# A change to a kernel

A Trainium2 kernel in raw Bass. Each change is traced through the code before it is run; then its result is given, and at the end why.

## The inputs

The reference program's inputs, by name, type and shape:

~~~text
x: float32 [50000, 128]
src: int32 [62500]
dst: int32 [62500]
L0_gnn_W1: float32 [128, 128]
L0_gnn_b1: float32 [128]
L0_gnn_W2: float32 [128, 128]
L0_gnn_b2: float32 [128]
L1_gnn_We1: float32 [256, 128]
L1_gnn_be1: float32 [128]
L1_gnn_We2: float32 [128, 128]
L1_gnn_be2: float32 [128]
L1_gnn_Wn1: float32 [256, 128]
L1_gnn_bn1: float32 [128]
L1_gnn_Wn2: float32 [128, 128]
L1_gnn_bn2: float32 [128]
~~~

## The kernel

This version passes the check below. Parts that the changes do not touch are left out, as marked.

~~~python
from contextlib import ExitStack
import concourse.bass as bass
from concourse import mybir
F32 = mybir.dt.float32
BF16 = mybir.dt.bfloat16
I32 = mybir.dt.int32
F16 = mybir.dt.float16
ALU = mybir.AluOpType
ACT = mybir.ActivationFunctionType
P = 128
EPS = 1e-5
def gnn(nc, x, src, dst, W1, b1, W2, b2, We1, be1, We2, be2, Wn1, bn1, Wn2, bn2, out):
    N, D = x.shape
    E = src.shape[0]
    EP = 125
    ET = E // EP
    assert EP * ET == E and D == P
    B = 4
    GN = B * P
    G = -(-N // GN)
    NP = G * GN
    LASTP = (N - (G - 1) * GN) // B
    assert LASTP * B == N - (G - 1) * GN and G % 2 == 0
    TRASH = N
    with ExitStack() as ctx:
        def sb(name, shape, dt=F32):
            return ctx.enter_context(nc.sbuf_tensor(name, shape, dt))
        def ps(name, shape, dt=F32):
            return ctx.enter_context(nc.psum_tensor(name, shape, dt))
        def own(name):
            return ctx.enter_context(nc.semaphore(name))
        def table(name, cols=D):
            return nc.dram_tensor(name, [NP, cols], F32, kind="Internal").ap()
# ... lines 34 to 36 left out
        norm_tab = nc.dram_tensor("norm_tab", [P * G * B, 1], F32, kind="Internal").ap()
        deg_tab = nc.dram_tensor("deg_tab", [G * B, P], F32, kind="Internal").ap()
# ... lines 39 to 92 left out
        pD = [ps(f"pD{k}", [P, 512]) for k in range(2)]
        loaded = own("loaded"); consts = own("consts"); chain = own("chain")
        held = own("held"); held_dve = own("held_dve")
        ctx_sem = ExitStack()
        def sem(name):
            return ctx_sem.enter_context(nc.semaphore(name))
# ... lines 99 to 113 left out
        ctx_sem.close()
        def tiles(eng, body):
            body(0)
            with eng.Fori(1, ET) as t:
                body(t)
        def wait(eng, semaphore, value):
            if not (isinstance(value, int) and value <= 0):
                eng.wait_ge(semaphore, value)
        def groups(eng, body):
            body(0, 0, 0)
            body(1, 1, 0)
            with eng.Fori(1, G // 2 - 1) as i:
                body(2 * i, 0, i)
                body(2 * i + 1, 1, i)
            body(G - 2, 0, G // 2 - 1)
            body(G - 1, 1, G // 2 - 1)
        def rows_of(t, g):
            return t.rearrange("(g p i) d -> g p i d", p=P, i=B)[bass.ds(g, 1)].rearrange("g p i d -> (g p) i d")
        SLOTS = P
        HN = GN // 2
        T = 2 * G
        WIN = HN + SLOTS
        CS = 100
        CW = WIN + CS
        CL = (E - CW) // CS + 1
        KEY = 1 << 16
        win_tab = [nc.dram_tensor(f"win_tab{k}", [CL + 1, CW], I32, kind="Internal").ap() for k in range(2)]
        vpart_tab = nc.dram_tensor("vpart_tab", [6, D], BF16, kind="Internal").ap()
        deg16_tab = nc.dram_tensor("deg16_tab", [G * B, P], BF16, kind="Internal").ap()
        regular_i = sb("regular_i", [1, 4], I32)
        upper = sb("upper", [P, P])
        edge_f, loop, rank = code[0:2], code[2], code[3]
        off1 = sb("off1", [P, 1])
        check = sb("check", [P, 8])
# ... lines 148 to 176 left out
        vres = sb("vres", [1, 2, D])
        vp3 = sb("vp3", [3, 2, D], BF16)
        fcol = [sb(f"fcol{r}", [P, 4], I32) for r in range(4)]
        fx = [sb(f"fx{r}", [P, B, D]) for r in range(4)]
        fx2 = [sb(f"fx2{r}", [P, B, D]) for r in range(4)]
        fr = [sb(f"fr{r}", [P, 4, D]) for r in range(4)]
        fn = [sb(f"fn{r}", [P, 2]) for r in range(4)]
        fd = [sb(f"fd{r}", [3, GN], BF16) for r in range(4)]
        fhot = [sb(f"fhot{r}", [P, 2, HN]) for r in range(2)]
        fy = [sb(f"fy{r}", [P, B, D]) for r in range(4)]
        fe = [sb(f"fe{r}", [P, GN]) for r in range(2)]
        fs = [sb(f"fs{r}", [P, GN]) for r in range(2)]
        fm = [sb(f"fm{r}", [P, 2, D]) for r in range(2)]
        fst = [sb(f"fst{r}", [P, B, 6]) for r in range(4)]
        fmv = [sb(f"fmv{r}", [P, B, 2]) for r in range(4)]
        fsd = [sb(f"fsd{r}", [P, B]) for r in range(4)]
        frs = [sb(f"frs{r}", [P, B]) for r in range(4)]
        fnm = [sb(f"fnm{r}", [P, B]) for r in range(4)]
        ranked = own("ranked"); rank_off = own("rank_off"); win_built = own("win_built"); below_set = own("below_set")
        counted = own("counted"); first_set = own("first_set"); win_in = own("win_in"); checked = own("checked"); check_sum = own("check_sum")
        verdict_set = own("verdict_set")
        keys_set = own("keys_set"); keys_turned = own("keys_turned"); slots_set = own("slots_set")
        f_hot = own("f_hot"); f_hist = own("f_hist"); f_hp = own("f_hp"); f_in = own("f_in"); f_recip = own("f_recip"); f_norm = own("f_norm")
        f_degt = own("f_degt"); f_deg16 = own("f_deg16"); f_tabs = own("f_tabs"); f_fuse_pe = own("f_fuse_pe"); f_fuse = own("f_fuse"); f_parts = own("f_parts"); f_parts_in = own("f_parts_in")
        f_clean = own("f_clean")
        class Phase:
            def __init__(self, s):
                def four(name):
                    return [own(f"{name}_{s}_{r}") for r in range(4)]
                self.x_in = four("rows_of_group")
                self.x2_in = four("x_of_group") if s == 1 else None
                self.d_in = four("degrees_of_group") if s == 2 else None
                self.gathered = four("gathered")
                self.stored = [own(f"stored_{s}_{r}") for r in range(2)]
                self.col_set = own(f"col_set_{s}")
                self.hot_set = own(f"hot_set_{s}")
                self.summed = own(f"summed_{s}")
                self.evacuated = own(f"evacuated_{s}")
                self.mixed = own(f"mixed_{s}")
                self.scaled = own(f"scaled_{s}")
                self.rsum = own(f"rsum_{s}")
                self.radd = own(f"radd_{s}")
                self.hid = own(f"hid_{s}")
                self.hidact = own(f"hidact_{s}")
                self.outp = own(f"outp_{s}")
                self.posted = own(f"posted_{s}")
                self.rooted = own(f"rooted_{s}")
                self.inverted = own(f"inverted_{s}")
                self.result = own(f"result_{s}")
        phases = [Phase(s) for s in range(3)]
        LOADS = 2 + 8 + 2 + 4 + 2
        class At:
            def __init__(self, g, r, u):
                self.g, self.r, self.u = g, r, u
                self.b = r % 2
                self.half = 2 * u + r // 2
        def pipeline(eng, body, lead, lag):
            def fixed(j):
                def at(d):
                    g = j + d
                    return At(g, g % 4, g // 4) if 0 <= g < G else None
                return at
            def turning(i, jm):
                def at(d):
                    k = jm + d
                    return At(4 * i + k, k % 4, i + k // 4)
                return at
            for j in range(-lead, 4):
                body(fixed(j))
            with eng.Fori(1, G // 4) as i:
                for jm in range(4):
                    body(turning(i, jm))
            for j in range(4 * (G // 4), G + lag):
                body(fixed(j))
        def after(eng, semaphore, at, back=0):
            wait(eng, semaphore, at.g + (1 - back))
        def landed(eng, semaphore, at, dmas=1, back=0):
            wait(eng, semaphore[at.r], at.u * (16 * dmas) + 16 * dmas * (1 - back))
        def tables_complete(eng, s):
            for b in range(2):
                eng.wait_ge(phases[s].stored[b], 16 * (G // 2))
        def slow_sync(sp):
            sp.wait_ge(zero_set, 1)
            nz = 0
            for t in agg_tab:
                tz = t.rearrange("(c p q) d -> c p (q d)", p=P, q=3584 // D)
                for c in range(tz.shape[0]):
                    sp.dma_start(tz[c], zero[:, :]).then_inc(zeroed, 16)
                    nz += 1
            assert nz == 3 * NP * D // (P * 3584)
            sp.wait_ge(norm_ready, 2)
            sp.dma_start(norm_tab.rearrange("(p c) o -> p (c o)", p=P), nsrc[:, :]).then_inc(tabs_saved, 16)
            sp.wait_ge(deg_saved, 4)
            for c in range(4):
                m = min(P, G * B - c * P)
# ... lines 272 to 276 left out
                def load(g, b, u, s=s):
                    wait(sp, group_out[b], s * (G // 2) + u)
                    sp.dma_start(ga[b][:, :, :], rows_of(agg_tab[s], g)).then_inc(a_in[s][b], 16)
                    if s == 1:
                        if isinstance(g, int) and g == G - 1:
                            sp.dma_start(gx[b][0:LASTP, :, :], x[(G - 1) * GN:N, :].rearrange("(p i) d -> p i d", i=B)).then_inc(x_in[s][b], 16)
                        else:
                            sp.dma_start(gx[b][:, :, :], x[bass.ds(g * GN, GN), :].rearrange("(p i) d -> p i d", i=B)).then_inc(x_in[s][b], 16)
                    if s == 2:
                        sp.dma_start(gx[b][:, :, :], rows_of(x1_tab, g)).then_inc(x_in[s][b], 16)
                        sp.dma_start(gd[b][:, :], deg_tab.rearrange("(g i) p -> g (i p)", i=B)[bass.ds(g, 1), :]).then_inc(d_in[b], 16)
# ... lines 288 to 318 left out
        def slow_vector(dve, n, step):
# ... lines 320 to 327 left out
            def hots(b, t, u):
                wait(dve, hist_done, u)
                for k in range(2):
                    nc.vector.tensor_scalar(hot[b][0:EP, k, :], iota_c[0:EP, 0:P], code[2 * k][:, bass.ds(t, 1)], None, ALU.is_equal)
                    last = nc.vector.tensor_scalar(hotc[b][0:EP, k, :], iota_c[0:EP, :], code[2 * k + 1][:, bass.ds(t, 1)], None, ALU.is_equal)
                last.then_inc(hot_ready, 1)
# ... lines 334 to 341 left out
            for k, (d, r) in enumerate(((deg_out, nsrc), (deg_in, ndst))):
                step(nc.vector.tensor_scalar(rt[:, :], d[:, :], 1.0, None, ALU.max))
                inv = nc.vector.reciprocal(r[:, :], rt[:, :])
                if k == 0:
                    step(inv)
# ... lines 347 to 357 left out
            for s in range(3):
                def edges(t, s=s, n0=n[0]):
# ... lines 360 to 380 left out
                    if s == 2:
                        dve.wait_ge(edge_mlp, t + 1)
                        nc.vector.tensor_tensor(msg[:, :], pC[0][0:EP, 0:D], be1b[0:EP, :], ALU.add).then_inc(edge_act, 1)
                        dve.wait_ge(edge_act, t + 1)
                        nc.vector.tensor_scalar(msg[:, :], msg[:, :], 0.0, None, ALU.max).then_inc(msg_ready, 1)
                    dve.wait_ge(summed, t + 1 + s * ET)
                    nc.vector.tensor_copy(comb[:, :], pD[0][0:EP, 0:D]).then_inc(comb_ready, 1)
                tiles(dve, edges)
                n[0] += 4 * ET
                def bc(v, g):
                    return v[:, bass.ds(g * B, B)].rearrange("p (i o) -> p i o", o=1).to_broadcast([P, B, D])
                def bd(v):
                    return v[:, :].rearrange("p (o d) -> p o d", o=1).to_broadcast([P, B, D])
                per = {0: 3, 1: 5, 2: 4}[s]
                base = n[0]
                def post(g, b, u, s=s, per=per, base=base):
                    c = [0]
                    def link(ins):
                        c[0] += 1
                        ins.then_inc(chain, 1)
                        dve.wait_ge(chain, g * per + (base + c[0]))
                    def v3(t):
                        return t.rearrange("p (i d) -> p i d", i=B)
                    done = s * G + g
                    if s < 2:
                        dve.wait_ge(mult, done + 1)
                        link(nc.vector.tensor_tensor(y[b][:, :, :], v3(pB[b][:, :]), bc(ndst, g), ALU.mult))
                        link(nc.vector.tensor_tensor(z[b][:, :, :], y[b][:, :, :], bd(b1b if s == 0 else b2b), ALU.add))
                    if s == 0:
                        wait(dve, stored[s][b], 16 * u)
                        link(nc.vector.tensor_scalar(y[b][:, :, :], z[b][:, :, :], 0.0, None, ALU.max))
                        last = nc.vector.tensor_tensor(go[b][:, :, :], y[b][:, :, :], bc(nsrc, g), ALU.mult)
                    else:
                        dve.wait_ge(x_in[s][b], 16 * u + 16)
                        if s == 1:
                            link(nc.vector.scalar_tensor_tensor(y[b][:, :, :], z[b][:, :, :], 0.0, gx[b][:, :, :], ALU.max, ALU.add))
                        else:
                            dve.wait_ge(mult2, g + 1)
                            link(nc.vector.tensor_tensor(z[b][:, :, :], v3(pD[b][:, :]), bd(bn2b), ALU.add))
                            link(nc.vector.scalar_tensor_tensor(y[b][:, :, :], gx[b][:, :, :], 2.0, z[b][:, :, :], ALU.mult, ALU.add))
                        for i in range(B):
                            last = nc.vector.bn_stats(st[:, i, :], y[b][:, i, :])
                        link(last)
                        dve.sem_inc(held_dve, 1)
                        for i in range(B):
                            last = nc.vector.bn_aggr(mv[:, i, :], st[:, i, :])
                        last.then_inc(var_ready, 1)
                        dve.wait_ge(sd_ready, (s - 1) * G + g + 1)
                        link(nc.vector.reciprocal(rs[:, :], sd[:, :]))
                        wait(dve, stored[s][b], 16 * u)
                        for i in range(B):
                            last = nc.vector.tensor_scalar(go[b][:, i, :], y[b][:, i, :], mv[:, i, 0:1], rs[:, i:i + 1], ALU.subtract, ALU.mult)
                    assert c[0] == per
                    last.then_inc(group_out[b], 1)
                groups(dve, post)
                n[0] += per * G
        def slow_scalar(act):
            act.wait_ge(fuse_dve, 1)
# ... lines 439 to 444 left out
                    def edges(t):
                        act.wait_ge(edge_turned, t + 1)
                        nc.scalar.copy(edT[:, :, :], pB[0][:, 0:2 * EP].rearrange("p (k e) -> p k e", k=2)).then_inc(edge_copied, 1)
# ... lines 448 to 469 left out
            def hist(b, t, i, start=False, stop=False):
                pe.wait_ge(hot_ready, t + 1)
                for k in range(2):
                    last = nc.tensor.matmul(pA[k][:, 0:G * B], hot[b][0:EP, k, :], hotc[b][0:EP, k, :], start=start, stop=stop)
                return last
# ... lines 475 to 511 left out
                        m = msg[:, :]
                    nc.tensor.matmul(pD[0][0:EP, 0:D], same[:, :], m, start=True, stop=True).then_inc(summed, 1)
                tiles(pe, edges)
                def mm(g, b, u, s=s):
                    wait(pe, group_out[b], s * (G // 2) + u)
                    pe.wait_ge(a_in[s][b], 16 * u + 16)
                    if s == 2:
                        pe.wait_ge(x_in[s][b], 16 * u + 16)
                    for i in range(B):
                        last = nc.tensor.transpose(pA[b][:, i * P:(i + 1) * P], ga[b][:, i, :], ident[:, :])
                        if s == 2:
                            last = nc.tensor.transpose(pC[b][:, i * P:(i + 1) * P], gx[b][:, i, :], ident[:, :])
                    last.then_inc(turned, 1)
                    if s < 2:
                        pe.wait_ge(copied, s * G + g + 1)
                        for i in range(B):
                            last = nc.tensor.matmul(pB[b][:, i * P:(i + 1) * P], aT[b][:, i * P:(i + 1) * P],
                                                    (w1 if s == 0 else w2)[:, :], start=True, stop=True)
                        last.then_inc(mult, 1)
                    else:
                        pe.wait_ge(copied, 2 * g + (2 * G + 2))
                        nc.tensor.matmul(pB[b][:, :], wn1a[:, :], xT[b][:, :], start=True, stop=False)
                        nc.tensor.matmul(pB[b][:, :], wf[:, :], aT[b][:, :], start=False, stop=False)
                        pe.wait_ge(d_in[b], 16 * u + 16)
                        nc.tensor.matmul(pB[b][:, :], vrow[:, :], gd[b][:, :], start=False, stop=True).then_inc(mult, 1)
                        pe.wait_ge(hidden, g + 1)
                        for i in range(B):
                            last = nc.tensor.matmul(pD[b][:, i * P:(i + 1) * P], mT[b][:, i * P:(i + 1) * P], wn2[:, :], start=True, stop=True)
                        last.then_inc(mult2, 1)
                groups(pe, mm)
        def fast_sync(sp):
            sp.wait_ge(f_norm, 2)
            sp.dma_start(norm_tab.rearrange("(p c) o -> p (c o)", p=P), nsrc[:, :]).then_inc(f_tabs, 16)
            sp.wait_ge(f_deg16, 4)
            for c in range(4):
                m = min(P, G * B - c * P)
                sp.dma_start(deg16_tab[c * P:c * P + m, :], degT16[0:m, c, :]).then_inc(f_tabs, 16)
            sp.wait_ge(f_parts, 1)
            sp.dma_start(vpart_tab.rearrange("(o k) d -> o k d", o=1), vparts[:, :, :]).then_inc(f_parts_in, 16)
            sp.wait_ge(f_parts_in, 16)
            sp.dma_start(vp3[:, :, :], vpart_tab.rearrange("(k v) d -> k v d", v=2)).then_inc(f_parts_in, 16)
            for s in range(3):
                ph = phases[s]
                if s:
                    tables_complete(sp, s - 1)
                if s == 2:
                    sp.wait_ge(f_tabs, 16 * 5)
                def body(at, s=s, ph=ph):
                    g = at(0)
                    if g:
                        if s == 0:
                            after(sp, ph.hot_set, g, 4)
                        else:
                            after(sp, ph.posted, g, 4)
                            after(sp, ph.hid if s == 2 else ph.summed, g, 4)
                        sp.sem_inc(held, 1)
                        last = isinstance(g.g, int) and g.g == G - 1
                        for t, tab, arrived in ((fx, (x, hs_tab, x1_tab)[s], ph.x_in), (fx2, x, ph.x2_in)):
                            if t is fx2 and s != 1:
                                continue
                            if tab is x and last:
                                sp.dma_start(t[g.r][0:LASTP, :, :], x[(G - 1) * GN:N, :].rearrange("(p i) d -> p i d", i=B)).then_inc(arrived[g.r], 16)
                            else:
                                sp.dma_start(t[g.r][:, :, :], tab[bass.ds(g.g * GN, GN), :].rearrange("(p i) d -> p i d", i=B)).then_inc(arrived[g.r], 16)
                        if s == 2:
                            sp.dma_start(fd[g.r][:, :], deg16_tab.rearrange("(g i) p -> g (i p)", i=B)[bass.ds(g.g, 1), :].to_broadcast([3, GN])).then_inc(ph.d_in[g.r], 16)
                    g = at(-3)
                    if g:
                        after(sp, ph.result, g)
                        sp.sem_inc(held, 1)
                        if s < 2:
                            sp.dma_start((hs_tab, x1_tab)[s][bass.ds(g.g * GN, GN), :].rearrange("(p i) d -> p i d", i=B), go[g.b][:, :, :]).then_inc(ph.stored[g.b], 16)
                        elif isinstance(g.g, int) and g.g == G - 1:
                            sp.dma_start(out[(G - 1) * GN:N, :].rearrange("(p i) d -> p i d", i=B), go[g.b][0:LASTP, :, :]).then_inc(ph.stored[g.b], 16)
                        else:
                            sp.dma_start(out[bass.ds(g.g * GN, GN), :].rearrange("(p i) d -> p i d", i=B), go[g.b][:, :, :]).then_inc(ph.stored[g.b], 16)
                pipeline(sp, body, 0, 3)
            tables_complete(sp, 2)
        def fast_pool(pool):
            for r in range(4):
                nc.gpsimd.memset(fr[r][:, :, :], 0.0).then_inc(f_clean, 1)
                nc.gpsimd.memset(fn[r][:, :], 0.0).then_inc(f_clean, 1)
            pool.wait_ge(f_clean, 8)
            pool.wait_ge(slots_set, 1)
            pool.wait_ge(f_tabs, 16 * 5)
            for s in range(3):
                ph = phases[s]
                if s:
                    tables_complete(pool, s - 1)
                n_rows = 2 if s == 1 else 4
                def body(at, s=s, ph=ph, n_rows=n_rows):
                    g = at(1)
                    if g:
                        landed(pool, ph.gathered, g, n_rows, 1)
                        last = nc.gpsimd.tensor_copy(fcol[g.r][:, 0:2], sidx[:, :, bass.ds(g.g, 1)].rearrange("p h o -> p (h o)"))
                        if s != 1:
                            last = nc.gpsimd.tensor_copy(fcol[g.r][:, 2:4], (nidx, None, didx)[s][:, :, bass.ds(g.g, 1)].rearrange("p h o -> p (h o)"))
                        last.then_inc(ph.col_set, 1)
                    g = at(0)
                    if g:
                        after(pool, ph.col_set, g)
                        after(pool, ph.summed, g, 4)
                        if s == 0:
                            after(pool, ph.hot_set, g, 4)
                        pool.sem_inc(held, 1)
                        for k in range(n_rows):
                            if s == 0 and k > 1:
                                dest, tab, bound = fn[g.r][:, k - 2:k - 1], norm_tab, P * G * B - 1
                            else:
                                dest, tab, bound = fr[g.r][:, k, :], (x, hs_tab, x1_tab)[s], N - 1
                            nc.gpsimd.indirect_dma_start(out=dest, out_offset=None, in_=tab[:, :],
                                                         in_offset=bass.IndirectOffsetOnAxis(ap=fcol[g.r][:, k:k + 1], axis=0),
                                                         bounds_check=bound, oob_is_err=False).then_inc(ph.gathered[g.r], 16)
                pipeline(pool, body, 1, 0)
        def fast_vector(dve, n):
            def step(ins):
                n[0] += 1
                ins.then_inc(chain, 1)
                dve.wait_ge(chain, n[0])
            for k in range(SLOTS // 8):
                for h in range(2):
                    last = nc.vector.max(keys[0:G, h, 8 * k:8 * k + 8], wa[0:G, h, :])
                step(last)
                if k < SLOTS // 8 - 1:
# ... lines 636 to 641 left out
            def bits(dest, of, a, b, opa, opb=None):
                step(nc.vector.tensor_scalar(dest[:, :, :], of[:, :, :], a, b, opa, opb) if opb is not None
                     else nc.vector.tensor_scalar(dest[:, :, :], of[:, :, :], a, None, opa))
            SHR, SHL, AND = ALU.logical_shift_right, ALU.logical_shift_left, ALU.bitwise_and
# ... lines 646 to 660 left out
            def hots(t, b, u):
                wait(dve, f_hist, t - 1)
                nc.vector.tensor_scalar(hot[b][:, 0, :], iota_b[:, 0:P], srow[:, :, :].rearrange("p h g -> p (h g)")[:, bass.ds(t, 1)], None, ALU.is_equal)
                nc.vector.tensor_scalar(hotc[b][:, 0, :], iota_c[:, :], scol[:, :, :].rearrange("p h g -> p (h g)")[:, bass.ds(t, 1)], None, ALU.is_equal).then_inc(f_hot, 1)
            hots(0, 0, 0)
            hots(1, 1, 0)
            with dve.Fori(1, T // 2) as i:
                hots(2 * i, 0, i)
                hots(2 * i + 1, 1, i)
            for h in range(2):
                if h:
                    dve.wait_ge(f_in, 1)
                step(nc.vector.tensor_tensor(hp[:, :, :], iota_b[:, 0:64].rearrange("p (o q) -> p o q", o=1).to_broadcast([P, G, 64]),
                                             dq[:, h, :].rearrange("p (g o) -> p g o", o=1).to_broadcast([P, G, 64]), ALU.is_equal))
                nc.vector.tensor_tensor(hi[:, :, :], iota_b[:, 0:B].rearrange("p (o q) -> p o q", o=1).to_broadcast([P, G, B]),
                                        di[:, h, :].rearrange("p (g o) -> p g o", o=1).to_broadcast([P, G, B]), ALU.is_equal).then_inc(f_hp, 1)
            dve.wait_ge(f_hist, T)
            dve.wait_ge(f_in, 2)
            step(nc.vector.tensor_scalar(deg_out[:, :], pA[1][:, 0:G * B], 1.0, None, ALU.add))
            step(nc.vector.tensor_scalar(deg_in[:, :], pD[0][:, 0:G * B], 1.0, None, ALU.add))
            nc.vector.reciprocal(nsrc[:, :], deg_out[:, :])
            nc.vector.reciprocal(ndst[:, :], deg_in[:, :]).then_inc(f_recip, 1)
            dve.wait_ge(f_degt, 1)
            for c in range(4):
                m = min(P, G * B - c * P)
                nc.vector.tensor_copy(degT16[0:m, c, :], pB[0][0:m, c * P:(c + 1) * P]).then_inc(f_deg16, 1)
            dve.wait_ge(f_fuse_pe, 1)
            nc.vector.tensor_copy(we2T[:, :], pB[1][:, 0:D])
            nc.vector.tensor_tensor(wes[:, :], we1a[:, :], we1b[:, :], ALU.add).then_inc(f_fuse, 1)
            dve.wait_ge(f_fuse_pe, 2)
            nc.vector.tensor_copy(wf[:, :], pB[1][:, 128:128 + D])
            step(nc.vector.tensor_copy(vrow[:, :], pB[1][0:1, 256:256 + D]))
            for v, row in enumerate((vrow, be1r)):
                step(nc.vector.tensor_copy(vparts[:, 0 + v, :], row[:, :]))
                step(nc.vector.tensor_tensor(vres[:, 0, :], row[:, :], vparts[:, 0 + v, :], ALU.subtract))
                step(nc.vector.tensor_copy(vparts[:, 2 + v, :], vres[:, 0, :]))
                step(nc.vector.tensor_tensor(vres[:, 1, :], vres[:, 0, :], vparts[:, 2 + v, :], ALU.subtract))
                step(nc.vector.tensor_copy(vparts[:, 4 + v, :], vres[:, 1, :]))
            dve.sem_inc(f_parts, 1)
            dve.wait_ge(f_norm, 2)
            def per_group(v, g):
                return v[:, bass.ds(g.g * B, B)].rearrange("p (i o) -> p i o", o=1).to_broadcast([P, B, D])
            def bias(v):
                return v[:, :].rearrange("p (o d) -> p o d", o=1).to_broadcast([P, B, D])
            def v3(t):
                return t.rearrange("p (i d) -> p i d", i=B)
            for s in range(3):
                ph = phases[s]
                if s:
                    tables_complete(dve, s - 1)
                per = (1, 4, 4)[s]
                base = n[0]
                def hot_rows(g, s=s, ph=ph):
                    after(dve, ph.summed if s < 2 else ph.rsum, g, 2)
                    if s == 0:
                        dve.wait_ge(ph.x_in[g.r], 16 * g.u + 16)
                        nc.vector.tensor_tensor(y[g.b][:, :, :], fx[g.r][:, :, :], per_group(nsrc, g), ALU.mult)
                        landed(dve, ph.gathered, g, 4)
                    for h in range(2):
                        c = dcode[:, h, bass.ds(g.g, 1)]
                        if s == 0:
                            last = nc.vector.tensor_scalar(fhot[g.b][:, h, :], iota_b[:, :], c, fn[g.r][:, h:h + 1], ALU.is_equal, ALU.mult)
                        else:
                            last = nc.vector.tensor_scalar(fhot[g.b][:, h, :], iota_b[:, :], c, None, ALU.is_equal)
                    last.then_inc(ph.hot_set, 1)
                def link(g, k, ins, per=per, base=base):
                    ins.then_inc(chain, 1)
                    dve.wait_ge(chain, g.g * per + (base + k))
                def post(g, s=s, ph=ph, link=link):
                    if s == 0:
                        after(dve, ph.scaled, g)
                        link(g, 1, nc.vector.tensor_tensor(z[g.b][:, :, :], z[g.b][:, :, :], bias(b1b), ALU.add))
                        wait(dve, ph.stored[g.b], 16 * g.half)
                        nc.vector.scalar_tensor_tensor(go[g.b][:, :, :], z[g.b][:, :, :], 0.0, per_group(nsrc, g), ALU.max, ALU.mult).then_inc(ph.result, 1)
                        return
                    if s == 1:
                        after(dve, ph.scaled, g)
                        dve.wait_ge(ph.x2_in[g.r], 16 * g.u + 16)
                        link(g, 1, nc.vector.tensor_tensor(z[g.b][:, :, :], z[g.b][:, :, :], bias(b2b), ALU.add))
                        after(dve, ph.result, g, 4)
                        link(g, 2, nc.vector.scalar_tensor_tensor(fy[g.r][:, :, :], z[g.b][:, :, :], 0.0, fx2[g.r][:, :, :], ALU.max, ALU.add))
                    else:
                        after(dve, ph.outp, g)
                        link(g, 1, nc.vector.tensor_tensor(z[g.b][:, :, :], v3(pD[g.b][:, :]), bias(bn2b), ALU.add))
                        after(dve, ph.result, g, 4)
                        link(g, 2, nc.vector.scalar_tensor_tensor(fy[g.r][:, :, :], fx[g.r][:, :, :], 2.0, z[g.b][:, :, :], ALU.mult, ALU.add))
                    for i in range(B):
                        last = nc.vector.bn_stats(fst[g.r][:, i, :], fy[g.r][:, i, :])
                    link(g, 3, last)
                    dve.sem_inc(held_dve, 1)
                    for i in range(B):
                        last = nc.vector.bn_aggr(fmv[g.r][:, i, :], fst[g.r][:, i, :])
                    last.then_inc(ph.posted, 1)
                def invert(g, s=s, ph=ph, link=link):
                    after(dve, ph.rooted, g)
                    link(g, 4, nc.vector.reciprocal(frs[g.r][:, :], fsd[g.r][:, :]))
                    nc.vector.scalar_tensor_tensor(fnm[g.r][:, :], fmv[g.r][:, :, 0], -1.0, frs[g.r][:, :], ALU.mult, ALU.mult).then_inc(ph.inverted, 1)
                def body(at, s=s, ph=ph):
                    if s == 2 and at(0):
                        g = at(0)
                        after(dve, ph.rsum, g)
                        after(dve, ph.scaled, g)
                        after(dve, ph.hid, g, 2)
                        nc.vector.tensor_tensor(aT[g.b][:, :], pC[0][:, :], fs[g.b][:, :], ALU.add).then_inc(ph.radd, 1)
                    if at(1 if s < 2 else 2):
                        hot_rows(at(1 if s < 2 else 2))
                    if at(0 if s < 2 else -1):
                        post(at(0 if s < 2 else -1))
                    if s and at(-1 if s < 2 else -2):
                        invert(at(-1 if s < 2 else -2))
                pipeline(dve, body, 2 if s == 2 else 1, (0, 1, 2)[s])
                n[0] += per * G
        def fast_scalar(act):
            act.wait_ge(f_recip, 1)
            nc.scalar.activation(nsrc[:, :], nsrc[:, :], ACT.Sqrt).then_inc(f_norm, 1)
            nc.scalar.activation(ndst[:, :], ndst[:, :], ACT.Sqrt).then_inc(f_norm, 1)
            act.wait_ge(f_norm, 2)
            act.wait_ge(loaded, 16 * LOADS)
            for s in range(3):
                ph = phases[s]
                if s:
                    tables_complete(act, s - 1)
                def normalise(g, ph=ph):
                    after(act, ph.inverted, g)
                    wait(act, ph.stored[g.b], 16 * g.half)
                    for i in range(B):
                        last = nc.scalar.activation(go[g.b][:, i, :], fy[g.r][:, i, :], ACT.Identity,
                                                    scale=frs[g.r][:, i:i + 1], bias=fnm[g.r][:, i:i + 1])
                    last.then_inc(ph.result, 1)
                def root(g, ph=ph):
                    after(act, ph.posted, g)
                    nc.scalar.activation(fsd[g.r][:, :], fmv[g.r][:, :, 1], ACT.Sqrt, bias=eps[:, 0:1]).then_inc(ph.rooted, 1)
                def body(at, s=s, ph=ph, root=root, normalise=normalise):
                    g = at(1)
                    if g:
                        after(act, ph.summed, g)
                        if s < 2:
                            after(act, ph.mixed, g, 2)
                            nc.scalar.copy(aT[g.b][:, :], pA[g.b][:, :]).then_inc(ph.evacuated, 1)
                        else:
                            after(act, ph.hid, g, 2)
                            nc.scalar.copy(xT[g.b][:, :], pA[0][:, :])
                            nc.scalar.copy(fe[g.b][:, :], pA[1][:, :]).then_inc(ph.evacuated, 1)
                    if s == 2:
                        if at(-2):
                            root(at(-2))
                        if at(-3):
                            normalise(at(-3))
                        g = at(1)
                        if g:
                            after(act, ph.mixed, g)
                            after(act, ph.rsum, g, 2)
                            nc.scalar.activation(fm[g.b][:, :, :], pB[1][:, 0:2 * D].rearrange("p (h d) -> p h d", h=2), ACT.Relu)
                            after(act, ph.radd, g, 2)
                            nc.scalar.activation(fs[g.b][:, :], pB[0][:, :], ACT.Relu, bias=be1c[:, 0:1]).then_inc(ph.scaled, 1)
                        g = at(0)
                        if g:
                            after(act, ph.hid, g)
                            after(act, ph.outp, g, 2)
                            nc.scalar.activation(mT[g.b][:, :], pC[1][:, :], ACT.Relu, bias=bn1c[:, 0:1]).then_inc(ph.hidact, 1)
                        return
                    g = at(0)
                    if g:
                        after(act, ph.mixed, g)
                        after(act, ph.result if s == 0 else ph.posted, g, 2)
                        for i in range(B):
                            last = nc.scalar.activation(z[g.b][:, i, :], pB[g.b][:, i * D:(i + 1) * D], ACT.Identity,
                                                        scale=ndst[:, bass.ds(g.g * B + i, 1)])
                        last.then_inc(ph.scaled, 1)
                    if s == 1:
                        if at(-1):
                            root(at(-1))
                        if at(-2):
                            normalise(at(-2))
                pipeline(act, body, 1, (0, 2, 3)[s])
        def fast_tensor(pe):
            pe.wait_ge(keys_set, 1)
# ... lines 838 to 840 left out
            def hist(t, b, start=False, stop=False):
                pe.wait_ge(f_hot, t + 1)
                nc.tensor.matmul(pA[1][:, 0:G * B], hot[b][:, 0, :], hotc[b][:, 0, :], start=start, stop=stop).then_inc(f_hist, 1)
# ... lines 844 to 867 left out
            def halves(t, h):
                return t[:, :].rearrange("p (i h q) -> p h i q", i=B, h=2)[:, h]
            for s in range(3):
# ... lines 871 to 873 left out
                def sums(dest, rows, g, first):
                    for h in range(2):
                        last = nc.tensor.matmul(halves(dest, h), rows[:, h, :], fhot[g.b][:, h, :].rearrange("p (i q) -> p i q", i=B),
                                                start=first and h == 0, stop=h == 1, skip_group_check=True)
                    return last
# ... lines 879 to 896 left out
                def stage_b(g, s=s, ph=ph):
# ... lines 898 to 912 left out
                    last.then_inc(ph.mixed, 1)
                def body(at, s=s, ph=ph, stage_a=stage_a, stage_b=stage_b, sums=sums):
                    if at(1):
                        stage_a(at(1))
                    if s < 2:
                        if at(0):
                            stage_b(at(0))
                        return
                    g = at(0)
                    if g:
                        after(pe, ph.hot_set, g)
                        after(pe, ph.scaled, g)
                        after(pe, ph.radd, g, 1)
                        sums(pC[0], fm[g.b], g, True).then_inc(ph.rsum, 1)
                    g = at(-1)
                    if g:
                        after(pe, ph.hidact, g)
                        after(pe, ph.posted, g, 2)
                        for i in range(B):
                            last = nc.tensor.matmul(pD[g.b][:, i * P:(i + 1) * P], mT[g.b][:, i * P:(i + 1) * P], wn2[:, :], start=True, stop=True)
                        last.then_inc(ph.outp, 1)
                    if at(1):
                        stage_b(at(1))
                    g = at(0)
                    if g:
                        nc.tensor.matmul(pC[1][:, :], wn1a[:, :], xT[g.b][:, :], start=True, stop=False)
                        after(pe, ph.radd, g)
                        nc.tensor.matmul(pC[1][:, :], wf[:, :], aT[g.b][:, :], start=False, stop=False)
                        pe.wait_ge(ph.d_in[g.r], 16 * g.u + 16)
                        nc.tensor.matmul(pC[1][:, :], vp3[:, 0, :], fd[g.r][:, :], start=False, stop=True).then_inc(ph.hid, 1)
                pipeline(pe, body, 1, 1 if s == 2 else 0)
        block = ctx.enter_context(nc.Block())
        @block.sync
# ... lines 946 to 966 left out
        def _(pool):
            nc.gpsimd.memset(ones[:, :], 1.0).then_inc(consts, 1)
            nc.gpsimd.memset(eps[:, :], EPS).then_inc(consts, 1)
            nc.gpsimd.iota(iota_c[:, :], [[1, G * B]], base=0, channel_multiplier=0, allow_small_or_imprecise_dtypes=True).then_inc(consts, 1)
            nc.gpsimd.iota(iota_p[:, :], [[0, 1]], base=0, channel_multiplier=1, allow_small_or_imprecise_dtypes=True).then_inc(consts, 1)
            nc.gpsimd.iota(trash[:, :], [[0, 1]], base=TRASH, channel_multiplier=1, allow_small_or_imprecise_dtypes=True).then_inc(consts, 1)
            pool.wait_ge(consts, 5)
            nc.gpsimd.affine_select(out=ident[:, :], in_=ones[:, :], compare_op=ALU.is_equal, fill=0.0,
                                    base=0, pattern=[[-1, P]], channel_multiplier=1).then_inc(consts, 1)
            nc.gpsimd.affine_select(out=lower[:, :], in_=ones[:, :], compare_op=ALU.is_gt, fill=0.0,
                                    base=0, pattern=[[-1, P]], channel_multiplier=1).then_inc(consts, 1)
            nc.gpsimd.affine_select(out=upper[:, :], in_=ones[:, :], compare_op=ALU.is_gt, fill=0.0,
                                    base=0, pattern=[[1, P]], channel_multiplier=-1).then_inc(consts, 1)
            nc.gpsimd.memset(onesb[:, :], 1.0).then_inc(consts, 1)
            nc.gpsimd.memset(check[:, :], 0.0).then_inc(consts, 1)
            nc.gpsimd.iota(tile_first[:, :, :], [[HN, 2], [GN, G]], base=0, channel_multiplier=0, allow_small_or_imprecise_dtypes=True).then_inc(consts, 1)
            nc.gpsimd.iota(my_first[:, :], [[HN, 2]], base=0, channel_multiplier=GN, allow_small_or_imprecise_dtypes=True).then_inc(consts, 1)
            nc.gpsimd.iota(iota_b[:, :], [[1, HN]], base=0, channel_multiplier=0, allow_small_or_imprecise_dtypes=True).then_inc(consts, 1)
            pool.wait_ge(first_set, 1)
            pool.wait_ge(win_built, 64)
            for k in range(2):
                for h in range(2):
                    nc.gpsimd.indirect_dma_start(out=win_i[k][0:G, h, :], out_offset=None, in_=win_tab[k][:, :],
                                                 in_offset=bass.IndirectOffsetOnAxis(ap=first_i[0:G, h:h + 1], axis=0)).then_inc(win_in, 16)
            pool.wait_ge(verdict_set, 1)
            regular = pool.value_load(regular_i[0:1, 0:1], min_val=0, max_val=1)
            with pool.If(regular == 1):
                fast_pool(pool)
            with pool.Else():
                slow_pool(pool)
        @block.vector
        def _(dve):
            n = [0]
            def step(ins):
                n[0] += 1
                ins.then_inc(chain, 1)
                dve.wait_ge(chain, n[0])
            dve.wait_ge(loaded, 16 * LOADS)
            dve.wait_ge(consts, 7)
            dve.wait_ge(consts, 13)
            for k, v in enumerate((src_i, dst_i)):
                nc.vector.tensor_copy(edge_f[k][:, :], v[:, :])
            step(nc.vector.memset(rt[:, :], 0.0))
            for j in range(5):
                last = nc.vector.tensor_scalar(below[:, j, :, :], tile_first[0:EP, :, :], edge_f[1][:, j * CS:j * CS + 1], None, ALU.is_gt)
            last.then_inc(below_set, 1)
            step(nc.vector.tensor_tensor(loop[:, :], edge_f[0][:, :], edge_f[1][:, :], ALU.is_equal))
            step(nc.vector.tensor_tensor_scan(rank[:, :], loop[:, :], loop[:, :], 0.0, ALU.bypass, ALU.add))
            nc.vector.tensor_copy(check[0:EP, 3:4], rank[:, ET - 1:ET]).then_inc(ranked, 1)
            dve.wait_ge(counted, 1)
            step(nc.vector.tensor_scalar(first_win[0:G, :], pD[1][0:G, 0:2], -1.0, 0.0, ALU.add, ALU.max))
            nc.vector.tensor_scalar(first_i[0:G, :], first_win[0:G, :], float(CL), None, ALU.min).then_inc(first_set, 1)
            dve.wait_ge(rank_off, 1)
            step(nc.vector.tensor_scalar(off1[0:EP, :], pD[0][0:EP, 0:1], -1.0, None, ALU.add))
            step(nc.vector.scalar_tensor_tensor(rank[:, :], rank[:, :], off1[0:EP, 0:1], edge_f[1][:, :], ALU.add, ALU.not_equal))
            step(nc.vector.tensor_tensor_reduce(out=edge_f[0][:, :], in0=rank[:, :], in1=loop[:, :], scale=1.0, scalar=0.0,
                                                op0=ALU.mult, op1=ALU.add, accum_out=check[0:EP, 0:1]))
            dve.wait_ge(win_in, 64)
            for k in range(2):
                last = nc.vector.tensor_copy(win_f[k][0:G, :, :], win_i[k][0:G, :, :])
            step(last)
            nc.vector.tensor_tensor(wa[0:G, :, :], win_f[0][0:G, :, :], win_f[1][0:G, :, :], ALU.not_equal)
            for h in range(2):
                last = nc.vector.tensor_scalar(wb[0:G, h, :], win_f[1][0:G, h, :], my_first[0:G, h:h + 1], None, ALU.subtract)
            step(last)
            step(nc.vector.scalar_tensor_tensor(wa[0:G, :, :], wb[0:G, :, :], 0.0, wa[0:G, :, :], ALU.is_ge, ALU.mult))
            step(nc.vector.scalar_tensor_tensor(wa[0:G, :, :], wb[0:G, :, :], float(HN), wa[0:G, :, :], ALU.is_lt, ALU.mult))
            step(nc.vector.tensor_reduce(check[0:G, 4:6], wa[0:G, :, :], mybir.AxisListType.X, ALU.add))
            step(nc.vector.scalar_tensor_tensor(wb[0:G, :, :], wb[0:G, :, :], float(KEY), win_f[0][0:G, :, :], ALU.mult, ALU.add))
            step(nc.vector.scalar_tensor_tensor(wb[0:G, :, :], wb[0:G, :, :], 1.0, wa[0:G, :, :], ALU.add, ALU.mult))
            step(nc.vector.tensor_scalar(wa[0:G, :, :], wb[0:G, :, :], -1.0, None, ALU.add))
            step(nc.vector.tensor_tensor(check[0:G, 2:3], check[0:G, 4:5], check[0:G, 5:6], ALU.add))
            step(nc.vector.tensor_scalar(off1[0:G, :], check[0:G, 4:5], float(SLOTS), None, ALU.is_gt))
            step(nc.vector.scalar_tensor_tensor(check[0:G, 1:2], check[0:G, 5:6], float(SLOTS), off1[0:G, :], ALU.is_gt, ALU.add))
            dve.sem_inc(checked, 1)
            dve.wait_ge(check_sum, 1)
            for k, want in enumerate((0, 0, E - N, N)):
                last = nc.vector.tensor_scalar(verdict[:, k:k + 1], pD[0][0:1, 8 + k:9 + k], float(want), None, ALU.is_equal)
            step(last)
            nc.vector.tensor_reduce(regular_i[:, 0:1], verdict[:, 0:4], mybir.AxisListType.X, ALU.min).then_inc(verdict_set, 1)
            dve.wait_ge(verdict_set, 1)
            regular = dve.value_load(regular_i[0:1, 0:1], min_val=0, max_val=1)
            with dve.If(regular == 1):
                fast_vector(dve, list(n))
            with dve.Else():
                slow_vector(dve, n, step)
        @block.scalar
        def _(act):
            for k, v in enumerate((src, dst)):
                act.dma_start(win_tab[k][0:CL, :], bass.AP(v.tensor, v.offset, [[CS, CL], [1, CW]])).then_inc(win_built, 16)
                act.dma_start(win_tab[k][CL:CL + 1, :], v[E - CW:E].rearrange("(o n) -> o n", o=1)).then_inc(win_built, 16)
            act.wait_ge(verdict_set, 1)
            regular = act.value_load(regular_i[0:1, 0:1], min_val=0, max_val=1)
            with act.If(regular == 1):
                fast_scalar(act)
            with act.Else():
                slow_scalar(act)
# ... lines 1064 to 1081 left out
_INS = ['x', 'src', 'dst', 'L0_gnn_W1', 'L0_gnn_b1', 'L0_gnn_W2', 'L0_gnn_b2', 'L1_gnn_We1', 'L1_gnn_be1', 'L1_gnn_We2',
        'L1_gnn_be2', 'L1_gnn_Wn1', 'L1_gnn_bn1', 'L1_gnn_Wn2', 'L1_gnn_bn2']
def kernel(**inputs):
# ... lines 1085 to 1090 left out
    for name in _INS:
        a = _np.ascontiguousarray(inputs[name])
        arrays[f"in_{name}_dram"] = a
        args.append(nc.dram_tensor(f"in_{name}_dram", a.shape, _mybir.dt.from_np(a.dtype), kind="ExternalInput").ap())
    args.append(nc.dram_tensor("out_0_dram", args[0].shape, F32, kind="ExternalOutput").ap())
# ... lines 1096 to 1099 left out
~~~

## The check

Each version is built for the chip and then run in the instruction-level simulator with its race detector on. The run must end, and the outputs must be finite and agree with the reference within bounds. A version can fail by a data race, a semaphore race, a deadlock, NaN or inf, wrong values, a read of memory that it has not written, or a refusal by the build. The simulator fills memory that was never written with NaN and refuses most reads of bytes that still belong to an earlier tile.

## Change 1, to the kernel above

~~~diff
--- before.py
+++ after.py
@@ -221,6 +221,7 @@
                 self.outp = own(f"outp_{s}")
                 self.posted = own(f"posted_{s}")
                 self.rooted = own(f"rooted_{s}")
+                self.recip = own(f"recip_{s}")
                 self.inverted = own(f"inverted_{s}")
                 self.result = own(f"result_{s}")
         phases = [Phase(s) for s in range(3)]
@@ -708,7 +709,7 @@
                 ph = phases[s]
                 if s:
                     tables_complete(dve, s - 1)
-                per = (1, 4, 4)[s]
+                per = (1, 3, 3)[s]
                 base = n[0]
                 def hot_rows(g, s=s, ph=ph):
                     after(dve, ph.summed if s < 2 else ph.rsum, g, 2)
@@ -751,9 +752,10 @@
                     for i in range(B):
                         last = nc.vector.bn_aggr(fmv[g.r][:, i, :], fst[g.r][:, i, :])
                     last.then_inc(ph.posted, 1)
-                def invert(g, s=s, ph=ph, link=link):
+                def invert(g, ph=ph):
                     after(dve, ph.rooted, g)
-                    link(g, 4, nc.vector.reciprocal(frs[g.r][:, :], fsd[g.r][:, :]))
+                    nc.vector.reciprocal(frs[g.r][:, :], fsd[g.r][:, :]).then_inc(ph.recip, 1)
+                    after(dve, ph.recip, g)
                     nc.vector.scalar_tensor_tensor(fnm[g.r][:, :], fmv[g.r][:, :, 0], -1.0, frs[g.r][:, :], ALU.mult, ALU.mult).then_inc(ph.inverted, 1)
                 def body(at, s=s, ph=ph):
                     if s == 2 and at(0):
@@ -1011,7 +1013,7 @@
                 last = nc.vector.tensor_scalar(below[:, j, :, :], tile_first[0:EP, :, :], edge_f[1][:, j * CS:j * CS + 1], None, ALU.is_gt)
             last.then_inc(below_set, 1)
             step(nc.vector.tensor_tensor(loop[:, :], edge_f[0][:, :], edge_f[1][:, :], ALU.is_equal))
-            step(nc.vector.tensor_tensor_scan(rank[:, :], loop[:, :], loop[:, :], 0.0, ALU.bypass, ALU.add))
+            step(nc.vector.tensor_tensor_scan(rank[:, :], loop[:, :], loop[:, :], 0.0, ALU.add, ALU.max))
             nc.vector.tensor_copy(check[0:EP, 3:4], rank[:, ET - 1:ET]).then_inc(ranked, 1)
             dve.wait_ge(counted, 1)
             step(nc.vector.tensor_scalar(first_win[0:G, :], pD[1][0:G, 0:2], -1.0, 0.0, ALU.add, ALU.max))
~~~

### Trace

1. The diff by hunk.
- `Phase` gains `self.recip = own(f"recip_{s}")`, which is three more semaphores.
- `per` becomes `(1, 3, 3)`, so the `chain` thresholds in `link` and the advance `n[0] += per * G` alter.
- `invert` takes the reciprocal off `chain` and onto `ph.recip`; it touches `frs`, `fnm`, `fsd` and `fmv`.
- The scan into `rank` changes its operators from bypass/add to add/max, with `loop` as both inputs.

2. Are there semaphores for the new names? Each phase had ten in its three always-present groups (`x_in`, `gathered`, `stored`) and fifteen singles. Phases 1 and 2 add four each, so the total goes from 83 to 86. The printed `own` lines add about forty more. The Trainium skill's overview page gives 256 per core, and `ctx_sem.close()` comes before the phases are made. Room remains on the printed lines.

3. Does `chain` still count exactly? With s = 0, `post` calls `link(g, 1, ...)` only, so group g waits for base + g + 1, and per = 1 fits. With s = 1 each `post` makes links 1, 2 and 3, and `invert` makes none.
- g = 0 waits for base + 1, + 2, + 3.
- g = 1 waits for base + 4, + 5, + 6.
- g = 10 waits for base + 31 to + 33, after exactly 30 increments.
- g = G - 1 ends at base + 3G, and `n[0] += per * G` hands that base to s = 2, where three links recur.

Every wait is met by its own increment and no earlier one.

4. The old count deserves resolving. The body runs `post(at(0))` before `invert(at(-1))`, so post 1 would reach only base + 4 at its first link while per = 4 asks for base + 5. The old fast branch therefore does not add up as printed. A passing run would then suggest that the other branch was taken, which printed lines cannot settle. In the new code the count depends only on `post` order, so this stall is absent. The fast branch must still be traced, since the verdict may now select it.

5. Does the scan give the same running count? `loop` is an `is_equal` result, 0 or 1, and the start is 0.0. The new state is max(state + loop, loop). For 0,1,1,0 the states are 0,1,2,2. State never falls below zero, so max never bites, and the result is the prefix sum `check[0:EP, 3:4]` wants, N in total. The operands, dtype and `step` are unchanged. If bypass already kept the state, the verdict is the same; if it did not, the verdict may change to the fast branch.

6. Is the reciprocal visible to the next instruction? The Trainium skill's VectorE page says a same-engine read after write needs a wait. Here `.then_inc(ph.recip, 1)` is followed by `after(dve, ph.recip, g)`, which asks for g + 1: 1 at g = 0, 2 at g = 1, G at the last. Only `invert` increments it, in group order, so `frs` has landed before the `fnm` operation reads it. `fmv` was completed through `posted`, then `rooted`.

7. May `frs[r]` be overwritten while ScalarE still scales with it? `invert(g + 4)` follows `post(g + 4)`, whose `after(dve, ph.result, g, 4)` requires result at g + 1, hence `normalise(g)` done. The same line protects `fnm` and `fy`.

8. Does a cycle remain in phase 1? At body j, ScalarE does `root(j-1)` on posted j, which body j-1 of VectorE gave. `normalise(j-2)` needs inverted j-1, made by VectorE in body j-1 after `rooted` from ScalarE body j-1. VectorE `post(j)` needs result j-3, from ScalarE body j-2. The store of g - 2 that `normalise(g)` needs happens in sync body g + 1, behind only earlier results. No printed wait closes a ring.

9. Phase 2: VectorE runs `post(j-1)` then `invert(j-2)`, whose `rooted` comes from ScalarE body j. `root` there precedes that body's `mixed` wait, and its own need, posted j-1, comes from VectorE body j-1. `radd` of j needs `rsum` of j, and `hid` of j follows `radd`. `outp` of j-1 needs `hidact` of ScalarE body j-1. The order closes without a loop.

10. Parts of `fast_vector`, `fast_tensor`, `stage_a` and `stage_b` are left out, so their traffic is not judged.

11. Weighing: nothing printed fails. The riskiest new access is the `fnm` read of `frs`, closed by `after(dve, ph.recip, g)`. The residual risk is the fast branch becoming active through the scan. The forecast is that the version passes.

Verdict before the run: it passes the check (chance of passing: 77 in 100).

### Result

The version deadlocked.

~~~text
DeadlockException: Deadlock detected!
simulate(): machine quiescent with 5 timeline(s) still parked — deadlock:
  Core 0: ACT waits for PE, PE waits for SP, SP waits for ACT.
  The program has branches, so an instruction said to be still to come may never run.
  Core 0: ACT is stuck at I-4073 (EventSemaphore, just before kernel.py:804): summed_2 (Sem156) is 4 and must be >= 5. PE I-5269 (Matmult, kernel.py:897) would add 1, but comes 8 instructions after I-5261, where PE is stuck; 5 more instructions would add to it.
  Core 0: PE is stuck at I-5261 (EventSemaphore, just before kernel.py:896): rows_of_group_2_0 (Sem243) is 16 and must be >= 32. SP I-385 (DMACopy, kernel.py:576) would add 16, but comes 7 instructions after I-365, where SP is stuck; 1 more instruction would add to it.
  Core 0: SP is stuck at I-365 (EventSemaphore, just before kernel.py:588): result_2 (Sem143) is 0 and must be >= 1. ACT I-4082 (Activation, kernel.py:789) would add 1, but comes 7 instructions after I-4073, where ACT is stuck; 9 more instructions would add to it.
  Core 0: PL is stuck at I-1212 (EventSemaphore, just before kernel.py:623): summed_2 (Sem156) is 4 and must be >= 5. PE I-5269 (Matmult, kernel.py:897) would add 1, but comes 8 instructions after I-5261, where PE is stuck; 5 more instructions would add to it.
  Core 0: DVE is stuck at I-2421 (EventSemaphore, just before kernel.py:766): rsum_2 (Sem152) is 3 and must be >= 4. PE I-5274 (Matmult, kernel.py:878) would add 1, but comes 11 instructions after I-5261, where PE is stuck; 6 more instructions would add to it.
~~~

## Trying a fix

ACT in body 3 of phase 2 waits for `summed_2` 5, group 4's sum. PE cannot make it before `rows_of_group_2_0` is 32, the load of group 4 in SP body 4. SP is held in body 3 by the store of group 0, needing `result_2` 1. But `normalise(at(-3))` for group 0 stands in ACT body 3, behind that `summed` wait. Step 9 left SP out of the ring. The fault was already in the fast branch: the old `chain` count could not pass phase 1 there, so the passing run took the slow branch, and the new scan set the verdict to fast. A repair must let load j + 1 precede result j - 3. Storing one body later in phase 2 does so, and keeps ScalarE's order; phase 1 already normalises one body before its store.

~~~diff
--- before.py
+++ after.py
@@ -577,5 +577,5 @@
                         if s == 2:
                             sp.dma_start(fd[g.r][:, :], deg16_tab.rearrange("(g i) p -> g (i p)", i=B)[bass.ds(g.g, 1), :].to_broadcast([3, GN])).then_inc(ph.d_in[g.r], 16)
-                    g = at(-3)
+                    g = at(-3 if s < 2 else -4)
                     if g:
                         after(sp, ph.result, g)
@@ -587,5 +587,5 @@
                         else:
                             sp.dma_start(out[bass.ds(g.g * GN, GN), :].rearrange("(p i) d -> p i d", i=B), go[g.b][:, :, :]).then_inc(ph.stored[g.b], 16)
-                pipeline(sp, body, 0, 3)
+                pipeline(sp, body, 0, 3 if s < 2 else 4)
             tables_complete(sp, 2)
         def fast_pool(pool):
~~~

SP body j now waits for result j - 4, given by ACT body j - 1, so load j + 1 no longer depends on ACT body j. `normalise(j - 3)` needs the store of j - 5, issued in SP body j - 1 after an earlier result, so `go` closes no ring. Lag 4 still stores group G - 1. Loads keep their `posted` and `hid` guards. The residual risk is a fault late in phase 2 or in left-out lines, which the deadlock hid. Chance of passing: 83 in 100.

The patched version passed the check.

The run confirms the ring and its cure; which operator behaviour kept the passing run off the fast branch stays untested, and the patched version was not run on a chip. "A repair must let load j + 1 precede result j - 3" is too strong: in `fast_scalar`, putting phase 2's `root` and `normalise` above the `summed` wait would also break this ring (not run). The patch keeps the whole change and gives up only the earlier phase 2 store.

## Why change 1 failed

The rule, from the code: a queue does not pass its own unmet wait. A store that waits for a result therefore may not stand ahead, in the same queue, of a load which the producer still needs before it can give that result.

These lines stood harmless in the passing kernel because its fast branch was not taken. Likely `ALU.bypass` left `rank` without a running count, so the N test in `verdict` failed.

A chip that takes the fast branch would hang too, since these are semaphore waits in each engine's own stream (not run).

The trace in hindsight. Step 9 went wrong: "The order closes without a loop." It never placed SP's `at(-3)` store against its next load. Step 8 had looked at the store for phase 1 only, where `normalise` sits one body earlier. Writing phase 2's body 3 for SP, ScalarE and PE would have pointed to the ring; PE's wait for the load of group 4 stands in left-out lines, and the message gives it.

Step 9 also noted that `root` precedes the `mixed` wait but not that it follows the `summed` wait for j+1. Step 2's "about forty" is 32 on the printed `own` lines outside `Phase`, which leaves its conclusion unchanged.

Step 4 was right that the old fast branch would stall, yet left open which branch the passing run took. Its stall together with the pass settles that: the slow one. Step 5 then kept the new branch choice as a "may", and step 11 treated it as residual risk, though the altered scan was the reason to expect a branch that the passing run had not taken. Steps 3 and 6, on the chain count and the reciprocal, hold.

To carry over. When a change can flip a runtime verdict onto a branch that the passing run is not known to have taken, trace that whole branch as new code. In each phase, compare the body in which a queue waits to store a group with the loads from the same queue that the producer still needs before it can give that result.
